# A change to a kernel

A Trainium2 kernel in raw Bass. Each change is traced through the code before it is run; then its result is given, and at the end why.

## The inputs

From the reference program:

~~~python
kernel_name = 'mk_xattn_ffn_d4_seqx_r8_4c4521'
~~~

The reference program's inputs, by name, type and shape:

~~~text
x: float32 [16, 56, 128]
ctx_1024: float32 [16, 1500, 128]
fside_1x16xSxS2_0: float32 [1, 16, 56, 1500]
mask_Bx1x1xS2_ff0: float32 [16, 1, 1, 1500]
L0_xattn_Wq: float32 [128, 128]
L0_xattn_bq: float32 [128]
L0_xattn_Wkv: float32 [128, 256]
L0_xattn_bkv: float32 [256]
L0_xattn_Wo: float32 [128, 128]
L0_xattn_bo: float32 [128]
L0_ffn_ln1_w: float32 [2, 128]
L0_ffn_ln1_b: float32 [2, 128]
L0_ffn_ln2_w: float32 [2, 128]
L0_ffn_ln2_b: float32 [2, 128]
L0_ffn_wq: float32 [2, 128, 128]
L0_ffn_wk: float32 [2, 128, 128]
L0_ffn_wv: float32 [2, 128, 128]
L0_ffn_wo: float32 [2, 128, 128]
L0_ffn_bq: float32 [2, 128]
L0_ffn_bk: float32 [2, 128]
L0_ffn_bv: float32 [2, 128]
L0_ffn_bo: float32 [2, 128]
L0_ffn_gate_w: float32 [2, 128, 8]
L0_ffn_gate_b: float32 [2, 8]
L0_ffn_e_w1: float32 [2, 8, 128, 512]
L0_ffn_e_b1: float32 [2, 8, 512]
L0_ffn_e_w2: float32 [2, 8, 512, 128]
L0_ffn_e_b2: float32 [2, 8, 128]
L1_xattn_ln_m_g: float32 [128]
L1_xattn_ln_m_b: float32 [128]
L1_xattn_ln_l_g: float32 [128]
L1_xattn_ln_l_b: float32 [128]
L1_xattn_Wq: float32 [128, 1024]
L1_xattn_Wkv: float32 [128, 2048]
L1_xattn_Wout: float32 [1024, 128]
L1_ffn_W1: float32 [512, 128]
L1_ffn_b1: float32 [512]
L1_ffn_W2: float32 [128, 512]
L1_ffn_b2: float32 [128]
L2_ffn_gate_w: float32 [128, 8]
L2_ffn_w1: float32 [8, 128, 512]
L2_ffn_w2: float32 [8, 512, 128]
L3_xattn_Wq: float32 [128, 1024]
L3_xattn_Wk: float32 [128, 1024]
L3_xattn_Wv: float32 [128, 1024]
L3_xattn_Wo: float32 [1024, 128]
L3_ffn_W_in: float32 [21840, 128]
L3_ffn_b_in: float32 [21840]
L3_ffn_W_out: float32 [128, 21840]
~~~

## The kernel

This version passes the check below. Parts that the changes do not touch are left out, as marked.

~~~python
from contextlib import ExitStack
import concourse.bass as bass
from concourse import mybir
F32 = mybir.dt.float32
F32R = mybir.dt.float32r
U32 = mybir.dt.uint32
ALU = mybir.AluOpType
ACT = mybir.ActivationFunctionType
X = mybir.AxisListType.X
B, S, D, SK = 16, 56, 128, 1500
H = 16
PAIRS, TP = B // 2, 2 * S
TOK = B * S
HALF = TOK // 2
HQ = H * S
KT = 125
# ... lines 17 to 21 left out
DMA = 16
class Signals:
    def __init__(self, nc, stage):
        self.nc, self.stage, self.stack, self.by_name = nc, stage, ExitStack(), {}
# ... lines 26 to 31 left out
        self.nc, self.dram = nc, dram
# ... lines 33 to 35 left out
    def stage(self, name):
        if self.old is not None:
            self.old.stack.close()
        self.old, self.now = self.now, Signals(self.nc, f"s{self.count}_{name}")
        self.count += 1
        return self.now
    def clear_old(self, eng):
        if self.old is not None:
            for sem in self.old.by_name.values():
                eng.sem_clear(sem)
# ... lines 46 to 57 left out
def alloc(c, stack):
    def sb(name, shape, dt=F32):
        return stack.enter_context(c.nc.sbuf_tensor(f"sb{c.count}_{name}", shape, dt))
    return sb
def stage_load(c):
    nc, d, sg = c.nc, c.dram, c.stage("load")
    with nc.Block() as block:
        @block.sync
        def _(sp):
            sp.dma_start(c.x[:], d["x"].rearrange("(t p) d -> p t d", p=TP)).then_inc(sg["loaded"], DMA)
            sp.dma_start(c.ident[:], d["ident"]).then_inc(sg["loaded"], DMA)
            sp.dma_start(c.ones[:], d["ones"]).then_inc(sg["loaded"], DMA)
            sp.wait_ge(sg["loaded"], 3 * DMA)
def stage_norm(c, src, dst, dst_t=None, affine=None):
    nc, d, sg = c.nc, c.dram, c.stage("norm")
    ps = c.ps
    with ExitStack() as st:
        sb = alloc(c, st)
# ... lines 76 to 83 left out
            def _(sp):
                c.clear_old(sp)
                if affine:
                    for n, name in enumerate(affine):
                        sp.dma_start(gb[:, n, :], name).then_inc(sg["affine_loaded"], DMA)
                    sp.wait_ge(sg["affine_loaded"], 2 * DMA)
# ... lines 90 to 114 left out
            def _(act):
                act.wait_ge(sg["var_ready"], 1)
                act.activation(std[:], var[:], ACT.Sqrt).then_inc(sg["std_ready"], 1)
            if dst_t is not None:
                @block.tensor
                def _(pe):
                    pe.wait_ge(sg["dst_ready"], 1)
                    for t in range(PAIRS):
                        last = pe.transpose(ps[:, t // 4, (t % 4) * TP:(t % 4 + 1) * TP], dst[:, t, :],
                                            c.ident[0:TP, 0:TP])
                    last.then_inc(sg["transposed"], 1)
def stage_fold(c, name, hd, zt, n_out, biased):
    nc, d, sg = c.nc, c.dram, c.stage("fold")
    ps = c.ps
    with ExitStack() as st:
        sb = alloc(c, st)
        w = {k: sb(f"{k}_{name}", [hd, H, D]) for k in ("wqT", "wkT", "wvT", "wo")}
        m = sb(f"m_{name}", [D, H, D])
        qk = sb(f"qk_{name}", [D, B, H, S])
# ... lines 134 to 208 left out
def stage_context_norm(c):
    nc, d, sg = c.nc, c.dram, c.stage("ctxnorm")
    ps = c.ps
    NT = SK // KT
    with ExitStack() as st:
        sb = alloc(c, st)
        raw = sb("cn_raw", [KT, 2, NT, D])
# ... lines 216 to 223 left out
        scale = sb("cn_scale", [KT, 2, NT])
# ... lines 225 to 228 left out
        with nc.Block() as block:
# ... lines 230 to 286 left out
            def _(act):
# ... lines 288 to 291 left out
                def pair(i, final):
                    for j in range(2):
                        act.wait_ge(sg["shift"], i * 2 + (j + 1))
                        act.wait_ge(sg[f"rows_stored_{j}"], i * DMA + DMA)
                        for t in range(NT):
                            last = act.activation(z[:, j, t, :], raw[:, j, t, :], ACT.Identity,
                                                  scale=scale[:, j, t:t + 1], bias=shift[:, j, t:t + 1])
# ... lines 299 to 303 left out
                        for q in range(4):
                            act.wait_ge(sg["transposed"], i * 8 + (4 * j + q + 1))
                            act.activation(zt[:, j, q * 375:(q + 1) * 375], ps[:, 4 * j + q, 0:375], ACT.Identity,
                                           scale=gb[:, 0:1], bias=gb[:, 1:2]).then_inc(sg["zt_ready"], 1)
# ... lines 308 to 320 left out
def stage_attention(c, name, n_in, scale, own_keys, side):
    nc, d, sg = c.nc, c.dram, c.stage(name)
    ps = c.ps
    widths = [KT] * (SK // KT) + ([S] if own_keys else [])
    NT = len(widths)
    NK = sum(widths)
    NKP = KT * NT
    chunks = [(k, 500) for k in range(0, SK, 500)] + ([(SK, S)] if own_keys else [])
    NC = len(chunks)
# ... lines 330 to 332 left out
    S_BANK, U_BANK, A_BANK = 0, 4, 6
    ctx_rows = d["ctx1"] if own_keys else d["ctx"]
    ctx_cols = d["ctx1T"] if own_keys else d["ctxT"]
# ... lines 336 to 338 left out
    def use_of(i, j, u):
        return i * PAIR_USES + (CH + 1 + j * (5 + CH) + u)
    def bank_of(j, u):
        return A_BANK + (CH + 1 + j * (5 + CH) + u) % 2
# ... lines 343 to 346 left out
    def spread(first):
# ... lines 348 to 354 left out
    def slot_of(j, k):
        return S_BANK + 2 * ((j * NT + k) % 2)
# ... lines 357 to 362 left out
    with ExitStack() as st:
        sb = alloc(c, st)
        ct = sb("ct", [D, NK])
        ct_hi = [sb(f"ct_hi{j}", [D, NKP], F32R) for j in range(2)]
        ct_lo = [sb(f"ct_lo{j}", [D, NKP], F32R) for j in range(2)]
        cn = [sb(f"cn{j}", [KT, NT, D]) for j in range(2)]
        qf = sb("qf", [D, HQ])
        q_hi = [sb(f"q_hi{j}", [D, HQ], F32R) for j in range(2)]
        q_lo = [sb(f"q_lo{j}", [D, HQ], F32R) for j in range(2)]
        part_max = sb("part_max", [TP, H // 2, NC])
# ... lines 373 to 376 left out
        negsel = sb("negsel", [16, H // 2, TP])
# ... lines 378 to 381 left out
        u_norm = sb("u_norm", [D, H, TP])
        y_sb = sb("y_sb", [TP, D])
        if side:
            side_rows = sb("side_rows", [TP, H // 2, SK])
            side_cols = sb("side_cols", [KT, NT, HQ])
            mask_rows = sb("mask_rows", [D, SK], F32R)
# ... lines 388 to 396 left out
        with nc.Block() as block:
            @block.sync
            def _(sp):
                c.clear_old(sp)
                sp.dma_start(negsel[:], d["negsel"]).then_inc(sg["constants"], DMA)
                def load_t(n):
                    sp.dma_start(ct[:], ctx_cols[n]).then_inc(sg["t_loaded"], DMA)
                    sp.dma_start(qf[:], d["qk"][n]).then_inc(sg["t_loaded"], DMA)
                def load_n(n, j):
# ... lines 406 to 448 left out
            def _(pe):
                pe.sem_inc(sg["p_applied"], P_BUFS)
                pe.sem_inc(sg["a_full"], GRANTED)
                pe.sem_inc(sg["a_read"], GRANTED)
                for what in ("u_read", "sum_full", "p_ready", "u_made") + (("side_added",) if side else ()):
                    pe.sem_inc(sg[what], 1)
                def maxima(i, j, u, nj, hp, m):
                    k0, kn = chunks[m]
# ... lines 457 to 462 left out
                    last.then_inc(sg["a_full"], 1)
                def turn_maxima(i, j, u, n):
                    pe.wait_ge(sg["max_parts_ready"], n + 1)
                    pe.wait_ge(sg["a_read"], use_of(i, j, u - 1))
                    pe.transpose(ps[0:16, bank_of(j, u), 0:TP], max_parts[:], c.ident[0:TP, 0:TP]).then_inc(sg["a_full"], 1)
                def score(i, j, k, first, a):
                    n = batch(i, j)
                    if a == 0:
                        if k == 0:
                            pe.wait_ge(sg["parts_made"], n + 1)
                        if not (first and j == 0 and k < 2):
                            pe.wait_ge(sg["side_added"] if side else sg["p_ready"], n * NT + k)
# ... lines 475 to 480 left out
                    if k == 0 and a == 0:
                        pe.wait_ge(sg["a_read"], use_of(i, j, GRANTED if first and j == 0 else 0))
# ... lines 483 to 485 left out
                def apply(i, j, k, a):
                    n = batch(i, j)
                    kn = widths[k]
# ... lines 489 to 493 left out
                    last = pe.matmul(ps[:, U_BANK + a, 0:HALF], cn[j][0:kn, k, :],
                                     p_buf[buf_of(j, k)][0:kn, a * HALF:(a + 1) * HALF],
                                     start=(k == 0), stop=(k == NT - 1))
                    if a == 1:
                        last.then_inc(sg["p_applied"], 1)
                def total(i, j, n):
                    pe.wait_ge(sg["p_summed"], n * NT + P_BUFS)
                    pe.wait_ge(sg["a_read"], use_of(i, j, 0))
                    for a in range(2):
                        pe.matmul(ps[:, bank_of(j, a), 0:HALF], c.ones[0:KT, :], p_sum[:, a * HALF:(a + 1) * HALF],
                                  start=True, stop=True).then_inc(sg["a_full"], 1)
# ... lines 505 to 515 stand in the diff
                    pe.wait_ge(sg["constants"], (2 if side else 1) * DMA)
                    pe.wait_ge(sg["rows_loaded_0"], N_LOADS * DMA)
                    for u, (hp, m) in enumerate(todo):
                        maxima(0, 0, u + GRANTED - (CH + 1), 0, hp, m)
                    turn_maxima(0, 0, CH + GRANTED - (CH + 1), 0)
                def pair(i, first, final):
                    for j in range(2):
                        n = batch(i, j)
                        start, ahead = first and j == 0, not (final and j == 1)
                        for k in range(NT):
# ... lines 526 to 530 left out
                            score(i, j, k, first, 0)
                            if k == Y_AT and j == 0 and not first:
                                project(i)
                            if ahead and k == min(plan[j]):
                                pe.wait_ge(sg["high_made"], n + 2)
                                pe.wait_ge(sg["a_read"], use_of(i, j, first_chunk(j)))
                                if side:
# ... lines 538 to 555 left out
                def epilogue():
                    for a in range(2):
                        apply(PAIRS - 1, 1, NT - 1, a)
                    pe.wait_ge(sg["a_read"], use_of(PAIRS - 1, 1, 2))
                    pe.sem_inc(sg["a_full"], CH + 1)
                    pe.sem_inc(sg["a_read"], CH + 1)
# ... lines 562 to 565 left out
            def _(act):
# ... lines 567 to 585 left out
                def pair(i, first, final):
                    for j in range(2):
                        n = batch(i, j)
                        start, ahead = first and j == 0, not (final and j == 1)
                        for k in range(NT):
                            kn = widths[k]
# ... lines 592 to 614 left out
            def _(pool):
                pool.sem_inc(sg["p_summed"], P_BUFS)
                def pair(i, first, final):
                    for j in range(2):
                        n = batch(i, j)
                        for k in range(1, NT):
                            kn = widths[k]
# ... lines 622 to 634 left out
            def _(dve):
# ... lines 636 to 638 left out
                def split_q_low(n, j):
                    dve.tensor_tensor(q_lo[j][:], qf[:], q_hi[j][:].bitcast(F32), ALU.subtract).then_inc(
                        sg["parts_made"], 1)
                def read_maxima(i, j, u, hp, m):
                    k0, kn = chunks[m]
                    bank = bank_of(j, u)
                    dve.wait_ge(sg["a_full"], use_of(i, j, u + 1))
                    if side:
                        dve.wait_ge(sg["a_read"], use_of(i, j, u))
                        dve.sem_inc(sg["chunk_seen"], 1)
                        dve.tensor_tensor_reduce(scratch[:, 0:kn], ps[0:TP, bank, 0:kn], side_rows[:, hp, k0:k0 + kn],
                                                 1.0, -3.0e38, ALU.add, ALU.max,
                                                 part_max[:, hp, m:m + 1]).then_inc(sg["a_read"], 1)
                    else:
                        dve.tensor_reduce(part_max[:, hp, m:m + 1], ps[0:TP, bank, 0:kn], X, ALU.max).then_inc(
                            sg["a_read"], 1)
                def finish_maxima(i, j, u, n, nj):
                    dve.wait_ge(sg["a_read"], use_of(i, j, u))
                    dve.tensor_reduce(row_max[:], part_max[:], X, ALU.max).then_inc(sg["row_max"], 1)
# ... lines 658 to 661 left out
                    dve.tensor_tensor(max_parts[:, H // 2:H], row_max[:], max_hi[:].bitcast(F32),
                                      ALU.subtract).then_inc(sg["max_parts_ready"], 1)
                    bank = bank_of(j, u)
                    dve.wait_ge(sg["a_full"], use_of(i, j, u + 1))
                    dve.tensor_tensor(neg_max[nj][0:16, :].rearrange("p (a c) -> p a c", a=H // 2),
                                      ps[0:16, bank:bank + 1, 0:TP].to_broadcast([16, H // 2, TP]), negsel[:],
                                      ALU.mult).then_inc(sg["a_read"], 1)
                def invert(i, j, n, quarter):
                    if quarter == 0:
                        dve.wait_ge(sg["a_read"], use_of(i, j, 2))
                    cols = slice(quarter * HQ // 4, (quarter + 1) * HQ // 4)
                    dve.reciprocal(recip[:, cols], recip[:, cols]).then_inc(sg["inverted"], 1)
                def normalise(j, n):
                    dve.wait_ge(sg["inverted"], n * 4)
                    dve.wait_ge(sg["u_read"], n + 1)
                    u = u_norm[:, :, (1 - j) * S:(2 - j) * S]
                    dve.tensor_tensor(u, u, recip[:].rearrange("p (h q) -> p h q", q=S), ALU.mult).then_inc(
# ... lines 679 to 688 stand in the diff
                            dve.memset(ct_hi[j][:, NK:NKP].bitcast(F32), 0.0)
                            dve.memset(ct_lo[j][:, NK:NKP].bitcast(F32), 0.0)
                    for j in range(2):
                        dve.memset(neg_max[j][:].bitcast(F32), 0.0)
                    if side:
                        dve.memset(mask_rows[:].bitcast(F32), 0.0)
                    dve.memset(ones_r[:].bitcast(F32), 1.0).then_inc(sg["ones_made"], 1)
                    dve.wait_ge(sg["ones_made"], 1)
                    split_low(0, 0)
                    split_q_low(0, 0)
                    dve.wait_ge(sg["constants"], (2 if side else 1) * DMA)
                    for u, (hp, m) in enumerate(todo):
                        read_maxima(0, 0, u + GRANTED - (CH + 1), hp, m)
                    finish_maxima(0, 0, CH + GRANTED - (CH + 1), 0, 0)
                    if side:
                        dve.wait_ge(sg["side_cols_loaded"], DMA)
                def pair(i, first, final):
                    for j in range(2):
                        n = batch(i, j)
                        start, ahead = first and j == 0, not (final and j == 1)
                        for k in range(NT):
# ... lines 710 to 715 left out
                            if side:
# ... lines 717 to 719 left out
                                src = ps[0:KT, slot_of(j, k):slot_of(j, k) + 2, :]
                                dve.tensor_tensor(two(p_buf[buf_of(j, k)][:]), halves(src), two(side_cols[:, k, :]),
                                                  ALU.add).then_inc(sg["side_added"], 1)
                            if k in (1, 2) and not start:
                                invert(i, j, n, 2 * k - 2)
                                invert(i, j, n, 2 * k - 1)
                            if k == NORM_AT:
                                if not start:
                                    normalise(j, n)
# ... lines 729 to 731 left out
                                split_q_low(n + 1, 1 - j)
                            for u, chunk in coming:
                                read_maxima(i, j, u, *chunk)
                            if k == NT - 1 and ahead:
                                finish_maxima(i, j, first_chunk(j) + CH, n + 1, 1 - j)
                def epilogue():
                    for quarter in range(4):
                        invert(PAIRS, 0, B, quarter)
# ... lines 740 to 745 stand in the diff
        @block.sync
        def _(sp):
            c.clear_old(sp)
            sp.dma_start(y[:], d["y"].rearrange("t p d -> p t d")).then_inc(sg["y_loaded"], DMA)
            sp.wait_ge(sg["y_loaded"], DMA)
        @block.vector
        def _(dve):
            dve.wait_ge(sg["y_loaded"], DMA)
            dve.tensor_tensor(c.x[:], c.x[:], y[:], ALU.add).then_inc(sg["x_added"], 1)
            if biased:
                dve.wait_ge(sg["x_added"], 1)
                dve.tensor_tensor(c.x[:], c.x[:], c.ybias[:].unsqueeze(1).to_broadcast([TP, PAIRS, D]),
                                  ALU.add).then_inc(sg["x_added"], 1)
def stage_store(c):
    nc, d, sg = c.nc, c.dram, c.stage("store")
    with nc.Block() as block:
        @block.sync
        def _(sp):
            c.clear_old(sp)
            sp.dma_start(d["out"].rearrange("(t p) d -> p t d", p=TP), c.x[:]).then_inc(sg["stored"], DMA)
            sp.wait_ge(sg["stored"], DMA)
def stage_own_keys(c, z, zt):
    nc, d, sg = c.nc, c.dram, c.stage("own")
    with nc.Block() as block:
        @block.sync
        def _(sp):
            c.clear_old(sp)
            for j in range(2):
                rows = d["ctx1"][:, SK:SK + S, :].rearrange("(t j) q d -> j q t d", j=2)
                sp.dma_start(rows[j], z[j * S:(j + 1) * S, :, :]).then_inc(sg["stored"], DMA)
            sp.dma_start(d["ctx1T"][:, :, SK:SK + S].rearrange("b p q -> p b q"),
                         zt[:].rearrange("p (b q) -> p b q", q=S)).then_inc(sg["stored"], DMA)
            sp.wait_ge(sg["stored"], 3 * DMA)
def stage_qkv(c, layer, zt, q_t, k_t, v_ext, wo, wo_bias):
    nc, d, sg = c.nc, c.dram, c.stage("qkv")
    ps = c.ps
    with ExitStack() as st:
        sb = alloc(c, st)
# ... lines 784 to 788 left out
            def _(sp):
                c.clear_old(sp)
                for k in ("wq", "wk", "wv"):
                    sp.dma_start(w[k][:], d[f"f0_{k}"][layer]).then_inc(sg["weights"], DMA)
                sp.dma_start(wo[:], d["f0_wo"][layer]).then_inc(sg["weights"], DMA)
                sp.dma_start(bqk[:], d["f0_bqk"][layer]).then_inc(sg["weights"], DMA)
                sp.dma_start(bvo[:], d["f0_bvo"][layer:layer + 1]).then_inc(sg["weights"], DMA)
# ... lines 796 to 811 left out
            def _(act):
                act.wait_ge(sg["weights"], 6 * DMA)
                act.wait_ge(sg["qk_product"], 1)
                act.activation(two(q_t[:]), halves(ps[:, 0:2, :]), ACT.Identity, bias=bqk[:, 0:1]).then_inc(sg["q_ready"], 1)
                act.wait_ge(sg["qk_product"], 2)
                act.activation(two(k_t[:]), halves(ps[:, 2:4, :]), ACT.Identity, bias=bqk[:, 1:2]).then_inc(sg["k_ready"], 1)
# ... lines 818 to 826 left out
def stage_self_attention(c, r, q_t, k_t, v_ext, wo, wo_bias):
    nc, d, sg = c.nc, c.dram, c.stage("self")
    ps = c.ps
    S_BANK, T_BANK, O_BANK, Y_BANK = 0, 4, 6, 7
    G = 4
    with ExitStack() as st:
        sb = alloc(c, st)
# ... lines 834 to 851 left out
        with nc.Block() as block:
            @block.sync
            def _(sp):
                c.clear_old(sp)
                sp.dma_start(head_of[:], d["head_of"]).then_inc(sg["masks"], DMA)
                sp.dma_start(causal[:], d["causal"]).then_inc(sg["masks"], DMA)
# ... lines 858 to 867 left out
            def _(pe):
# ... lines 869 to 889 left out
                def project(n):
                    pe.wait_ge(sg["o_t_ready"], n)
                    pe.matmul(ps[0:TP, Y_BANK, D:2 * D], o_t[:], wo[:], start=True, stop=True).then_inc(
                        sg["y_product"], 1)
# ... lines 894 to 940 left out
            def _(dve):
                def mask(n):
# ... lines 943 to 963 left out
                def add_y(n, i):
                    dve.wait_ge(sg["y_product"], n)
                    rt = r[:, bass.ts(i, 1), :]
                    dve.tensor_tensor(rt, rt, ps[0:TP, Y_BANK:Y_BANK + 1, D:2 * D], ALU.add).then_inc(
                        sg["y_added_or_start"], 1)
# ... lines 969 to 985 left out
    nc, d, sg = c.nc, c.dram, c.stage("top2")
    ps = c.ps
    with ExitStack() as st:
        sb = alloc(c, st)
# ... lines 990 to 1004 left out
            def _(sp):
                c.clear_old(sp)
                sp.dma_start(gw[:], gate_w).then_inc(sg["weights"], DMA)
                sp.dma_start(gb[:], gate_b).then_inc(sg["weights"], DMA)
                sp.dma_start(earlier[:], d["earlier"]).then_inc(sg["weights"], DMA)
# ... lines 1010 to 1020 left out
            def _(act):
                act.wait_ge(sg["less_max"], 1)
                act.activation(ex[:], ex[:], ACT.Exp).then_inc(sg["exp_done"], 1)
# ... lines 1024 to 1051 left out
    nc, d, sg = c.nc, c.dram, c.stage("cap")
    ps = c.ps
    with ExitStack() as st:
        sb = alloc(c, st)
        gw = sb("gw", [D, E])
        same = sb("same", [TP, TP])
        before = sb("before", [TP, TP])
# ... lines 1059 to 1069 left out
            def _(sp):
                c.clear_old(sp)
                sp.dma_start(gw[:], d["f2_gate_w"]).then_inc(sg["weights"], DMA)
                sp.dma_start(same[:], d["same"]).then_inc(sg["weights"], DMA)
                sp.dma_start(before[:], d["before"]).then_inc(sg["weights"], DMA)
# ... lines 1075 to 1089 left out
            def _(act):
                act.wait_ge(sg["less_max"], 1)
                act.activation(pr[:], pr[:], ACT.Exp).then_inc(sg["exp_done"], 1)
# ... lines 1093 to 1127 left out
def stage_experts(c, ht, acc, cw, w1, w2, b1=None, b2=None):
    nc, d, sg = c.nc, c.dram, c.stage("experts")
    ps = c.ps
    F = DFF // 128
    with ExitStack() as st:
        sb = alloc(c, st)
# ... lines 1134 to 1140 left out
        UP, DOWN = 0, 4
# ... lines 1142 to 1244 left out
    nc, sg = c.nc, c.stage("add")
    with nc.Block() as block:
        @block.sync
        def _(sp):
            c.clear_old(sp)
        @block.vector
        def _(dve):
            dve.tensor_tensor(dst[:], dst[:], src[:], ALU.add).then_inc(sg["added"], 1)
# ... lines 1253 to 1255 left out
        sb = alloc(c, st)
# ... lines 1257 to 1274 left out
def layer1_ffn(c):
    with ExitStack() as st:
        sb = alloc(c, st)
# ... lines 1278 to 1280 left out
        nc, d, sg = c.nc, c.dram, c.stage("ternary")
        ps = c.ps
# ... lines 1283 to 1290 left out
        with nc.Block() as block:
            @block.sync
            def _(sp):
                c.clear_old(sp)
                sp.dma_start(w[0][:], d["f1_w1T"]).then_inc(sg["weights"], DMA)
                sp.dma_start(w[1][:], d["f1_w2T"].rearrange("p f d -> p (f d)")).then_inc(sg["weights"], DMA)
                sp.dma_start(b1[:], d["f1_b1"]).then_inc(sg["weights"], DMA)
                sp.dma_start(b2[:], d["f1_b2"]).then_inc(sg["weights"], DMA)
# ... lines 1299 to 1340 left out
            def _(act):
                act.wait_ge(sg["weights"], 4 * DMA)
                for f in range(F):
                    act.wait_ge(sg["up_full"], f + 1)
                    bank = 2 * (f % 3)
                    act.activation(two(g[:, f, :]), halves(ps[:, bank:bank + 2, :]), ACT.Gelu,
                                   bias=b1[:, f:f + 1]).then_inc(sg["gelu_done"], 1)
def layer2_attention(c):
    with ExitStack() as st:
        sb = alloc(c, st)
# ... lines 1351 to 1353 left out
        nc, d, sg = c.nc, c.dram, c.stage("a2")
        ps = c.ps
# ... lines 1356 to 1362 left out
        def slot(bank, t, n=TP):
# ... lines 1364 to 1366 left out
            def _(sp):
                c.clear_old(sp)
                sp.dma_start(k_rows[:], d["own_rows"]).then_inc(sg["loaded"], DMA)
                sp.dma_start(k_cols[:], d["own_cols"]).then_inc(sg["loaded"], DMA)
                sp.dma_start(causal[:], d["causal"]).then_inc(sg["loaded"], DMA)
# ... lines 1372 to 1387 left out
            def _(act):
                act.wait_ge(sg["less_max"], 1)
                act.activation(sc[:], sc[:], ACT.Exp).then_inc(sg["exp_done"], 1)
                act.wait_ge(sg["p_turned"], 1)
                act.activation(p_t[:].rearrange("p (a t) k -> p a (t k)", a=2), ps[0:TP, 2:4, 0:HALF], ACT.Copy).then_inc(
                    sg["p_t_ready"], 1)
# ... lines 1394 to 1417 left out
        sb = alloc(c, st)
# ... lines 1419 to 1425 left out
    nc, d, sg = c.nc, c.dram, c.stage("mask")
    with ExitStack() as st:
        sb = alloc(c, st)
# ... lines 1429 to 1433 left out
            def _(sp):
                c.clear_old(sp)
                sp.dma_start(m[:], d["mask"]).then_inc(sg["loaded"], DMA)
                sp.wait_ge(sg["low"], 1)
                sp.dma_start(d["mask_parts"][:, 0, :], hi[:].bitcast(F32)).then_inc(sg["stored"], DMA)
                sp.dma_start(d["mask_parts"][:, 1, :], lo[:].bitcast(F32)).then_inc(sg["stored"], DMA)
                sp.wait_ge(sg["stored"], 2 * DMA)
            @block.vector
            def _(dve):
                dve.wait_ge(sg["loaded"], DMA)
                dve.tensor_copy(hi[:], m[:]).then_inc(sg["high"], 1)
                dve.wait_ge(sg["high"], 1)
                dve.tensor_tensor(lo[:], m[:], hi[:].bitcast(F32), ALU.subtract).then_inc(sg["low"], 1)
# ... lines 1447 to 1451 left out
        sb = alloc(c, st)
        z = sb("z", [TP, PAIRS, D])
        stage_norm(c, c.x, z)
        nc, d, sg = c.nc, c.dram, c.stage("tree")
# ... lines 1456 to 1476 left out
            def _(sp):
                c.clear_old(sp)
                sp.dma_start(platform[:], d["platform"]).then_inc(sg["constants"], DMA)
                sp.dma_start(fan_less[:], d["fan_less"]).then_inc(sg["constants"], DMA)
# ... lines 1481 to 1572 left out
def program(nc, d):
    with ExitStack() as st:
        c = Core(nc, d)
        sb = alloc(c, st)
        c.x = sb("x", [TP, PAIRS, D])
        c.ident = sb("ident", [128, 128])
        c.ones = sb("ones", [128, 128])
        c.ybias = sb("ybias", [TP, D])
        c.ps = st.enter_context(nc.psum_tensor("ps", [128, 8, 512], F32))
        stage_load(c)
        def attend(name, hd, scale, latents=False, side=False):
            with ExitStack() as inner:
                n_prod = alloc(c, inner)(f"n_{name}", [D, H, D])
                with ExitStack() as prep:
                    z = alloc(c, prep)(f"z_{name}", [TP, PAIRS, D])
                    zt = alloc(c, prep)(f"zt_{name}", [D, TOK])
                    if latents:
                        stage_norm(c, c.x, z, None)
                        stage_norm(c, z, z, zt, affine=(d["ln_l_g"], d["ln_l_b"]))
                        stage_own_keys(c, z, zt)
# ... lines 1593 to 1600 stand in the diff
        if LAST >= 3:
            stage_context_norm(c)
            attend("a1", 64, 64 ** -0.5, latents=True)
        if LAST >= 4:
            layer1_ffn(c)
        if LAST >= 5:
            layer2_attention(c)
        if LAST >= 6:
            layer2_ffn(c)
        if LAST >= 7:
            stage_mask(c)
            attend("a3", 64, 1.0, side=True)
# ... lines 1613 to 1615 left out
def kernel(**a):
# ... lines 1617 to 1629 left out
    ctx = a["ctx_1024"]
# ... lines 1631 to 1654 left out
    side = a["fside_1x16xSxS2_0"]
    put("side_rows", side.reshape(H // 2, TP, SK).transpose(1, 0, 2))
    put("side_cols", side.reshape(HQ, SK // KT, KT).transpose(2, 1, 0))
    mask = a["mask_Bx1x1xS2_ff0"].reshape(B, SK)
# ... lines 1659 to 1678 left out
    own = ctx[:, :S, :]
# ... lines 1680 to 1693 left out
    before = same & (r[None, :] < r[:, None])
# ... lines 1695 to 1703 left out
    dram = {k: nc.dram_tensor(k, v.shape, _mybir.dt.from_np(v.dtype), kind="ExternalInput").ap() for k, v in ins.items()}
    dram["qk"] = nc.dram_tensor("qk", (B, D, HQ), F32, kind="Internal").ap()
    dram["y"] = nc.dram_tensor("y", (PAIRS, TP, D), F32, kind="Internal").ap()
    dram["ctx1"] = nc.dram_tensor("ctx1", (B, SK + S, D), F32, kind="Internal").ap()
    dram["ctx1T"] = nc.dram_tensor("ctx1T", (B, D, SK + S), F32, kind="Internal").ap()
    dram["mask_parts"] = nc.dram_tensor("mask_parts", (B, 2, SK), F32, kind="Internal").ap()
    dram["out"] = nc.dram_tensor("out", (TOK, D), F32, kind="ExternalOutput").ap()
# ... lines 1711 to 1713 left out
~~~

## The check

Each version is built for the chip and then run in the instruction-level simulator with its race detector on. The run must end, and the outputs must be finite and agree with the reference within bounds. A version can fail by a data race, a semaphore race, a deadlock, NaN or inf, wrong values, a read of memory that it has not written, or a refusal by the build. The simulator fills memory that was never written with NaN and refuses most reads of bytes that still belong to an earlier tile.

## Change 1, to the kernel above

~~~diff
--- before.py
+++ after.py
@@ -505,11 +505,10 @@
                 def project(i):
                     pe.wait_ge(sg["u_made"], i * 2 + 1)
                     pe.wait_ge(sg["a_read"], use_of(i, 0, 2))
-                    for a in range(2):
-                        for h in range(H):
-                            last = pe.matmul(ps[0:TP, bank_of(0, 2 + a), 0:64], u_norm[:, h, :],
-                                             n_in[:, h, a * 64:(a + 1) * 64], start=(h == 0), stop=(h == H - 1))
-                        last.then_inc(sg["a_full"], 1)
+                    for h in range(H):
+                        last = pe.matmul(ps[0:TP, bank_of(0, 2), 0:D], u_norm[:, h, :], n_in[:, h, :],
+                                         start=(h == 0), stop=(h == H - 1))
+                    last.then_inc(sg["a_full"], 2)
                 def prologue():
                     pe.wait_ge(sg["high_made"], 1)
                     pe.wait_ge(sg["ones_made"], 1)
@@ -679,10 +678,8 @@
                         sg["u_made"], 1)
                 def read_y(i):
                     dve.wait_ge(sg["y_sb_free"], i)
-                    for a in range(2):
-                        dve.wait_ge(sg["a_full"], use_of(i, 0, 3 + a))
-                        dve.tensor_copy(y_sb[:, a * 64:(a + 1) * 64], ps[0:TP, bank_of(0, 2 + a), 0:64]).then_inc(
-                            sg["a_read"], 1)
+                    dve.wait_ge(sg["a_full"], use_of(i, 0, 4))
+                    dve.tensor_copy(y_sb[:], ps[0:TP, bank_of(0, 2), 0:D]).then_inc(sg["a_read"], 2)
                 def prologue():
                     for j in range(2):
                         if NKP > NK:
@@ -740,6 +737,351 @@
                     normalise(0, B)
                     read_y(PAIRS)
                 emit(dve, prologue, pair, epilogue)
+def stage_row_attention(c, name, n_in, scale, own_keys, side):
+    nc, d, sg = c.nc, c.dram, c.stage(name)
+    ps = c.ps
+    NK = SK + (S if own_keys else 0)
+    NT = -(-NK // KT)
+    NKP = NT * KT
+    chunks = [(0, 390), (390, 390), (780, 388), (1168, 388)] if own_keys else [(0, 500), (500, 500), (1000, 500)]
+    NC = len(chunks)
+    pieces = [(0, 4), (4, 8), (8, NT)]
+    NP = len(pieces)
+    R = 4
+    GROUPS = 2 * B
+    AHEAD = 2
+    BEHIND = 2
+    P_SLOTS, T_BUFS = 8, 3
+    SCORE_BANK, SCORE_BANKS = 0, 3
+    TURN_BANK, U_BANK, MISC_BANK = 3, 5, 7
+    QW = R * TP
+    ctx_rows = d["ctx1"] if own_keys else d["ctx"]
+    ctx_cols = d["ctx1T"] if own_keys else d["ctxT"]
+    LOADS_N = 2 if own_keys else 1
+    def chunks_at(s):
+        g, k = divmod(s + AHEAD + NT, NT)
+        if 0 <= g < GROUPS:
+            for ci in range(R * NC):
+                if ci * NT // (R * NC) == k:
+                    yield g, ci // NC, ci % NC
+    def pieces_at(s):
+        for g in (s // NT, s // NT + 1, s // NT + 2):
+            for r in range(R):
+                for j in range(NP):
+                    last_chunk = (r * NC + NC - 1) * NT // (R * NC)
+                    if 0 <= g < GROUPS and (g - 1) * NT - AHEAD + last_chunk + 1 + j == s:
+                        yield g, r, j
+    def chunk_no(g, r, m):
+        return (g * R + r) * NC + m
+    def piece_no(g, r, j):
+        return (g * R + r) * NP + j
+    def piece_cols(j):
+        return pieces[j][0] * KT, min(pieces[j][1] * KT, NK)
+    def exps_of_tile(g, k):
+        j = next(j for j in range(NP) if k < pieces[j][1])
+        return max(piece_no(g, r, jj) for r in range(R) for jj in range(j + 1)) + 1 if j == NP - 1 else \
+            piece_no(g, R - 1, j) + 1
+    def score_start(g):
+        return (g - 1) * NT - AHEAD
+    FIRST, LAST_SLOT = score_start(0), GROUPS * NT + BEHIND + 6
+    def split_t_at(s):
+        for n in range(B):
+            at = (FIRST, -4)[n] if n < 2 else score_start(2 * n - 2) + 4
+            if n == 0 and s == FIRST:
+                for m in range(NC + 1):
+                    yield n, m
+            elif n and 0 <= s - at < NC + 1:
+                yield n, s - at
+    with ExitStack() as st:
+        sb = alloc(c, st)
+        ct_hi = [sb(f"ct_hi{j}", [D, NK], F32R) for j in range(2)]
+        ct_lo = [sb(f"ct_lo{j}", [D, NK], F32R) for j in range(2)]
+        q_hi = [sb(f"q_hi{j}", [D, HQ], F32R) for j in range(2)]
+        q_lo = [sb(f"q_lo{j}", [D, HQ], F32R) for j in range(2)]
+        cn = [sb(f"cn{j}", [KT, NT, D]) for j in range(2)]
+        raw = sb("raw", [D, NT * D])
+        p = [sb(f"p{u}", [TP, NKP]) for u in range(P_SLOTS)]
+        pt = [sb(f"pt{b}", [KT, QW]) for b in range(T_BUFS)]
+        part_max = sb("part_max", [TP, P_SLOTS, NC])
+        less_max = sb("less_max", [TP, P_SLOTS])
+        part_sum = sb("part_sum", [TP, 2, R, NP])
+        total = sb("total", [TP, R])
+        inverse = sb("inverse", [TP, R])
+        select = sb("select", [R, R, TP])
+        spread = sb("spread", [D, QW])
+        minus = sb("minus", [D, D])
+        scaled = [sb(f"scaled{b}", [D, QW]) for b in range(2)]
+        u_norm = sb("u_norm", [D, H, TP])
+        if side:
+            side_rows = sb("side_rows", [TP, H // 2, SK])
+            mask_rows = sb("mask_rows", [TP, SK])
+        else:
+            zeros = sb("zeros", [TP, 390])
+        def block_of(g, r):
+            return (g % 2) * R + r
+        def slot_of(g, r):
+            return (g * R + r) % P_SLOTS
+        with nc.Block() as block:
+            @block.sync
+            def _(sp):
+                c.clear_old(sp)
+                def load_t(n):
+                    j = n % 2
+                    if n >= 2:
+                        sp.wait_ge(sg["scored"], chunk_no(2 * n - 2, 0, 0))
+                        sp.wait_ge(sg["t_low"], (NC + 1) * (n - 1))
+                    sp.dma_start(q_lo[j][:].bitcast(F32), d["qk"][n]).then_inc(sg["t_loaded"], DMA)
+                    if n:
+                        sp.wait_ge(sg["t_low"], (NC + 1) * n)
+                    sp.dma_start(raw[:, 0:NK], ctx_cols[n]).then_inc(sg["t_loaded"], DMA)
+                def load_n(n):
+                    j = n % 2
+                    if n >= 2:
+                        sp.wait_ge(sg["applied"], (2 * n - 2) * NT)
+                    sp.dma_start(cn[j][:, 0:SK // KT, :],
+                                 ctx_rows[n, 0:SK, :].rearrange("(t p) d -> p t d", p=KT)).then_inc(
+                        sg[f"n_loaded_{j}"], DMA)
+                    if own_keys:
+                        if n == 0:
+                            sp.wait_ge(sg["cleared"], 1)
+                        sp.dma_start(cn[j][0:S, NT - 1, :], ctx_rows[n, SK:SK + S, :]).then_inc(
+                            sg[f"n_loaded_{j}"], DMA)
+                def load_mask(n):
+                    if n:
+                        sp.wait_ge(sg["biased"], piece_no(2 * n, 0, 0))
+                    sp.dma_start(mask_rows[:], d["mask"][n:n + 1, :].to_broadcast([TP, SK])).then_inc(
+                        sg["mask_loaded"], DMA)
+                load_t(0)
+                if side:
+                    load_mask(0)
+                    for hp in range(H // 2):
+                        sp.dma_start(side_rows[:, hp, :], d["side_rows"][:, hp, :]).then_inc(sg[f"side_{hp}"], DMA)
+                        if hp == 2:
+                            sp.dma_start(select[:], d["negsel"][0:R, 0:R, :]).then_inc(sg["constants"], DMA)
+                            load_n(0)
+                            load_t(1)
+                else:
+                    sp.dma_start(select[:], d["negsel"][0:R, 0:R, :]).then_inc(sg["constants"], DMA)
+                    load_n(0)
+                    load_t(1)
+                load_n(1)
+                if side:
+                    load_mask(1)
+                for n in range(2, B):
+                    load_t(n)
+                    load_n(n)
+                    if side:
+                        load_mask(n)
+            @block.tensor
+            def _(pe):
+                def score(g, r, m):
+                    n, q = g // 2, chunk_no(g, r, m)
+                    j, bank = n % 2, SCORE_BANK + q % SCORE_BANKS
+                    if g % 2 == 0 and r == 0:
+                        pe.wait_ge(sg["t_high"], (NC + 1) * n + m + 2)
+                        pe.wait_ge(sg["t_low"], (NC + 1) * n + m + 2)
+                    if q >= SCORE_BANKS:
+                        pe.wait_ge(sg["seen"], q - SCORE_BANKS + 1)
+                    k0, kn = chunks[m]
+                    out = ps[0:TP, bank, 0:kn]
+                    rows = slice(block_of(g, r) * TP, (block_of(g, r) + 1) * TP)
+                    pe.matmul(out, q_hi[j][:, rows], ct_hi[j][:, k0:k0 + kn], start=True, stop=False)
+                    pe.matmul(out, q_lo[j][:, rows], ct_hi[j][:, k0:k0 + kn], start=False, stop=False)
+                    pe.matmul(out, q_hi[j][:, rows], ct_lo[j][:, k0:k0 + kn], start=False, stop=True).then_inc(
+                        sg["scored"], 1)
+                def turn(s):
+                    g, k = divmod(s, NT)
+                    pe.wait_ge(sg["exp_done"], exps_of_tile(g, k))
+                    if s >= 2:
+                        pe.wait_ge(sg["pt_ready"], s - 1)
+                    for r in range(R):
+                        last = pe.transpose(ps[0:KT, TURN_BANK + s % 2, r * TP:(r + 1) * TP],
+                                            p[slot_of(g, r)][:, k * KT:(k + 1) * KT], c.ident[0:TP, 0:TP])
+                    last.then_inc(sg["turned"], 1)
+                def apply(s):
+                    g, k = divmod(s, NT)
+                    j, b = (g // 2) % 2, s % T_BUFS
+                    if k == 0:
+                        if g % 2 == 0:
+                            pe.wait_ge(sg[f"n_loaded_{j}"], LOADS_N * DMA * (g // 4 + 1))
+                        if g >= 2:
+                            pe.wait_ge(sg["u_made"], g - 1)
+                    pe.wait_ge(sg["pt_ready"], s + 1)
+                    pe.matmul(ps[:, U_BANK + g % 2, 0:QW], cn[j][:, k, :], pt[b][:], start=(k == 0),
+                              stop=(k == NT - 1)).then_inc(sg["applied"], 1)
+                def turn_inverse(g):
+                    pe.wait_ge(sg["inverted"], g + 1)
+                    if g % 4 == 0 and g:
+                        pe.wait_ge(sg["y_read"], g // 4)
+                    elif g:
+                        pe.wait_ge(sg["scaled_ready"], g)
+                    pe.transpose(ps[0:R, MISC_BANK, 0:TP], inverse[:], c.ident[0:TP, 0:TP]).then_inc(
+                        sg["inverse_turned"], 1)
+                def spread_inverse(g):
+                    pe.wait_ge(sg["spread_ready"], g + 1)
+                    pe.matmul(ps[:, MISC_BANK, 0:QW], minus[:], spread[:], start=True, stop=True).then_inc(
+                        sg["inverse_spread"], 1)
+                def project(t):
+                    pe.wait_ge(sg["u_made"], 4 * t + 4)
+                    pe.wait_ge(sg["scaled_ready"], 4 * t + 4)
+                    for h in range(H):
+                        last = pe.matmul(ps[0:TP, MISC_BANK, 0:D], u_norm[:, h, :], n_in[:, h, :],
+                                         start=(h == 0), stop=(h == H - 1))
+                    last.then_inc(sg["y_product"], 1)
+                for s in range(FIRST, LAST_SLOT):
+                    g, k = divmod(s, NT)
+                    if 0 <= s < GROUPS * NT:
+                        turn(s)
+                    for x in chunks_at(s):
+                        score(*x)
+                    if 0 <= s - BEHIND < GROUPS * NT:
+                        apply(s - BEHIND)
+                    if k == 3 and g >= 4 and g % 4 == 0:
+                        project(g // 4 - 1)
+                    if 0 <= g < GROUPS and k == 5:
+                        turn_inverse(g)
+                    if 0 <= g < GROUPS and k == 7:
+                        spread_inverse(g)
+            @block.scalar
+            def _(act):
+                def split_t(n, m):
+                    j = n % 2
+                    if m == 0:
+                        act.wait_ge(sg["t_loaded"], 2 * DMA * (n + 1))
+                        if n >= 2:
+                            act.wait_ge(sg["scored"], chunk_no(2 * n - 2, 0, 0))
+                        act.activation(q_hi[j][:], q_lo[j][:].bitcast(F32), ACT.Copy).then_inc(sg["t_high"], 1)
+                    else:
+                        k0, kn = chunks[m - 1]
+                        act.activation(ct_hi[j][:, k0:k0 + kn], raw[:, k0:k0 + kn], ACT.Copy).then_inc(sg["t_high"], 1)
+                def copy_turned(s):
+                    b = s % T_BUFS
+                    act.wait_ge(sg["turned"], s + 1)
+                    if s >= T_BUFS:
+                        act.wait_ge(sg["applied"], s - T_BUFS + 1)
+                    act.activation(pt[b][:], ps[0:KT, TURN_BANK + s % 2, 0:QW], ACT.Copy).then_inc(sg["pt_ready"], 1)
+                def exponent(g, r, j):
+                    u = slot_of(g, r)
+                    act.wait_ge(sg["max_ready"], g * R + r + 1)
+                    k0, k1 = piece_cols(j)
+                    act.activation(p[u][:, k0:k1], p[u][:, k0:k1], ACT.Exp, bias=less_max[:, u:u + 1],
+                                   accum_out=part_sum[:, g % 2, r, j:j + 1]).then_inc(sg["exp_done"], 1)
+                def copy_scaled(g):
+                    act.wait_ge(sg["inverse_spread"], g + 1)
+                    if g >= 2:
+                        act.wait_ge(sg["u_made"], g - 1)
+                    act.activation(scaled[g % 2][:], ps[:, MISC_BANK, 0:QW], ACT.Copy).then_inc(sg["scaled_ready"], 1)
+                for s in range(FIRST, LAST_SLOT):
+                    g, k = divmod(s, NT)
+                    for x in split_t_at(s):
+                        split_t(*x)
+                    if 0 <= s < GROUPS * NT:
+                        copy_turned(s)
+                    for x in pieces_at(s):
+                        exponent(*x)
+                    if 0 <= g < GROUPS and k == 8:
+                        copy_scaled(g)
+            if side:
+                @block.gpsimd
+                def _(pool):
+                    for g in range(GROUPS):
+                        n = g // 2
+                        for r in range(R):
+                            hp = block_of(g, r)
+                            for j in range(NP):
+                                if r == 0 and j == 0 and g % 2 == 0:
+                                    pool.wait_ge(sg["mask_loaded"], DMA * (n + 1))
+                                if n == 0 and j == 0:
+                                    pool.wait_ge(sg[f"side_{hp}"], DMA)
+                                if g >= 2:
+                                    pool.wait_ge(sg["turned"], (g - 2) * NT + pieces[j][1])
+                                k0, k1 = piece_cols(j)
+                                pool.tensor_tensor(p[slot_of(g, r)][:, k0:k1], side_rows[:, hp, k0:k1],
+                                                   mask_rows[:, k0:k1], ALU.add).then_inc(sg["biased"], 1)
+            @block.vector
+            def _(dve):
+                def split_t(n, m):
+                    j = n % 2
+                    dve.wait_ge(sg["t_high"], (NC + 1) * n + m + 1)
+                    if m == 0:
+                        dve.tensor_tensor(q_lo[j][:], q_lo[j][:].bitcast(F32), q_hi[j][:].bitcast(F32),
+                                          ALU.subtract).then_inc(sg["t_low"], 1)
+                    else:
+                        k0, kn = chunks[m - 1]
+                        dve.tensor_tensor(ct_lo[j][:, k0:k0 + kn], raw[:, k0:k0 + kn],
+                                          ct_hi[j][:, k0:k0 + kn].bitcast(F32), ALU.subtract).then_inc(sg["t_low"], 1)
+                def maximum(g, r, m):
+                    q, u = chunk_no(g, r, m), slot_of(g, r)
+                    k0, kn = chunks[m]
+                    dve.wait_ge(sg["scored"], q + 1)
+                    if side:
+                        dve.wait_ge(sg["biased"], piece_no(g, r, m) + 1)
+                        added = p[u][:, k0:k0 + kn]
+                    else:
+                        if g >= 2:
+                            dve.wait_ge(sg["turned"], (g - 2) * NT + min(-(-(k0 + kn) // KT), NT))
+                        added = zeros[:, 0:kn]
+                    dve.tensor_tensor_reduce(p[u][:, k0:k0 + kn], ps[0:TP, SCORE_BANK + q % SCORE_BANKS, 0:kn], added,
+                                             scale, -3.0e38, ALU.add, ALU.max,
+                                             part_max[:, u, m:m + 1]).then_inc(sg["seen"], 1)
+                    if m == NC - 1:
+                        dve.wait_ge(sg["seen"], q + 1)
+                        dve.tensor_reduce(less_max[:, u:u + 1], part_max[:, u, :], X, ALU.max, negate=True).then_inc(
+                            sg["max_ready"], 1)
+                def invert(g):
+                    dve.wait_ge(sg["exp_done"], piece_no(g, R - 1, NP - 1) + 1)
+                    if g:
+                        dve.wait_ge(sg["inverted"], g)
+                    dve.tensor_reduce(total[:], part_sum[:, g % 2, :, :], X, ALU.add).then_inc(sg["totalled"], 1)
+                    dve.wait_ge(sg["totalled"], g + 1)
+                    if g:
+                        dve.wait_ge(sg["inverse_turned"], g)
+                    dve.reciprocal(inverse[:], total[:]).then_inc(sg["inverted"], 1)
+                def make_spread(g):
+                    dve.wait_ge(sg["inverse_turned"], g + 1)
+                    dve.tensor_tensor(spread[0:R, :].rearrange("p (a c) -> p a c", a=R),
+                                      ps[0:R, MISC_BANK:MISC_BANK + 1, 0:TP].to_broadcast([R, R, TP]), select[:],
+                                      ALU.mult).then_inc(sg["spread_ready"], 1)
+                def normalise(g):
+                    dve.wait_ge(sg["applied"], (g + 1) * NT)
+                    dve.wait_ge(sg["scaled_ready"], g + 1)
+                    if g >= 4 and g % 4 == 0:
+                        dve.wait_ge(sg["y_product"], g // 4)
+                    half, own = (g // 2) % 2, (g % 2) * 2 * R
+                    dve.tensor_tensor(u_norm[:, own:own + 2 * R, half * S:(half + 1) * S],
+                                      ps[:, U_BANK + g % 2, 0:QW].rearrange("p (h q) -> p h q", q=S),
+                                      scaled[g % 2][:].rearrange("p (h q) -> p h q", q=S), ALU.mult).then_inc(
+                        sg["u_made"], 1)
+                def add_y(t):
+                    dve.wait_ge(sg["y_product"], t + 1)
+                    dve.tensor_tensor(c.x[:, t, :], c.x[:, t, :], ps[0:TP, MISC_BANK, 0:D], ALU.add).then_inc(
+                        sg["y_read"], 1)
+                for j in range(2):
+                    if own_keys:
+                        dve.memset(cn[j][:, NT - 1, :], 0.0)
+                if own_keys:
+                    for u in range(P_SLOTS):
+                        dve.memset(p[u][:, NK:NKP], 0.0)
+                if not side:
+                    dve.memset(zeros[:], 0.0)
+                dve.memset(spread[:], 0.0)
+                dve.memset(minus[:], -1.0).then_inc(sg["cleared"], 1)
+                dve.wait_ge(sg["cleared"], 1)
+                dve.wait_ge(sg["constants"], DMA)
+                for s in range(FIRST, LAST_SLOT):
+                    g, k = divmod(s, NT)
+                    for x in split_t_at(s):
+                        split_t(*x)
+                    for x in chunks_at(s):
+                        maximum(*x)
+                    if k == 2 and 1 <= g <= GROUPS:
+                        normalise(g - 1)
+                    if k == 4 and g >= 4 and g % 4 == 0:
+                        add_y(g // 4 - 1)
+                    if 0 <= g < GROUPS and k == 3:
+                        invert(g)
+                    if 0 <= g < GROUPS and k == 6:
+                        make_spread(g)
 def stage_add_y(c, biased):
     nc, d, sg = c.nc, c.dram, c.stage("addy")
     with nc.sbuf_tensor(f"y_all{c.count}", [TP, PAIRS, D], F32) as y, nc.Block() as block:
@@ -1593,8 +1935,12 @@
                     else:
                         stage_norm(c, c.x, z, zt)
                     stage_fold(c, name, hd, zt, n_prod, biased=(name == "a0"))
-                stage_attention(c, name, n_prod, scale, latents, side)
-            stage_add_y(c, biased=(name == "a0"))
+                if name == "a0":
+                    stage_attention(c, name, n_prod, scale, latents, side)
+                else:
+                    stage_row_attention(c, name, n_prod, scale, latents, side)
+            if name == "a0":
+                stage_add_y(c, biased=True)
         attend("a0", D // H, (D // H) ** -0.5)
         if LAST >= 2:
             layer0_ffn(c)
~~~

### Trace

1. Hunks in order.
 - `project`: two 64-column groups become one 128-column group in `bank_of(0, 2)`, with `a_full` +2.
 - `read_y`: one copy of `ps[0:TP, bank_of(0, 2), 0:D]`, `a_read` +2.
 - New `stage_row_attention`: tiles `ct_hi/lo`, `q_hi/lo`, `cn`, `raw`, `p`, `pt` and others. Banks 0-2 hold scores, 3-4 turns, 5-6 U, 7 misc. About 25 new semaphores.
 - `attend`: a0 keeps `stage_attention` and `stage_add_y`; a1 and a3 use the new stage.

2. Does the merged projection keep its counts? `project` waits `a_read >= use_of(i, 0, 2)`, so uses 0 and 1 have been read, and use 0 is the last one in the same bank. The +2 takes `a_full` to `use_of(i, 0, 4)`, exactly the value `read_y` awaits. The copy's +2 restores `a_read`. The output is 128 fp32 columns, 512 bytes, within one bank. The Trainium skill's overview gives compute increments as 1, but its statement does not name a refusal of 2. Small doubt only.

3. Space for a1, NT=13, NK=1556, NKP=1625: ct 24896, q 14336, cn 13312, raw 6656, p 52000, pt 5376, u_norm 7168, zeros 1560, the rest about 7970. That is about 133 KB, plus 13.8 KB outside. For a3: ct 24000, q 14336, cn 12288, raw 6144, p 48000, pt 5376, side 48000, mask 6000, the rest about 15 KB, and 13.8 KB outside, near 193 KB against about 213 KB. Both fit.

4. PSUM operands: scores write at most 500 columns, turns 448, U 448, misc 448. Each fits one bank. GpSimd touches only `p`, `side_rows` and `mask_rows`, all SBUF. Legal.

5. Score banks. Chunk q uses bank q%3 and waits `seen >= q-2`, so chunk 3 waits for chunk 0's reduction. Turn bank s%2 waits `pt_ready >= s-1`, the copy of s-2. U bank g%2 waits `u_made >= g-1`, so `normalise(g-2)` is done. All closed by those waits.

6. Misc bank 7, group 4: `project(0)` at k=3 waits `scaled_ready >= 4`; `add_y(0)` follows at k=4; `turn_inverse(4)` waits `y_read >= 1`; `make_spread` waits `inverse_turned >= 5`; `spread_inverse` waits `spread_ready >= 5`. For g=5, `turn_inverse` waits `scaled_ready >= 5`. Ordered throughout.

7. Exp order, a1. The last chunks of rows 0..3 fall at k = 2, 5, 8, 12, so pieces fall at 1,2,3 / 4,5,6 / 7,8,9 / 11,12,13 relative to (g-1)NT. The count therefore rises in `piece_no` order. `turn(gNT)` needs piece (g,3,0), issued at gNT-2. No cycle. Tile 8 needs all 12, issued by gNT.

8. Reuse of `p`, 8 slots, two groups. Chunk m=3 of row 0 of group g is at slot (g-1)NT-2+2 and waits `turned >= (g-1)NT`, met by earlier turns. In a3 the pool waits `(g - 2) * NT + pieces[j][1]`, and the vector engine waits `biased` for the same 500 columns. Padding columns NK:NKP are zeroed once and never overwritten, since `piece_cols` stops at NK. `cn`'s tail rows are zeroed before `cleared`.

9. Values. `select` is the 4x4 corner of `negsel`; multiplied by the turned inverse and then by `minus`, the two negative signs cancel if `negsel` is a negative selector (its host lines are left out). Heads `own:own+8` and half `(g//2)%2` fill `u_norm` for pair t before `project(t)`. The last trip, g=32, k=3 and 4, is inside LAST_SLOT for both stages (423 and 391 are the last slots). Scale is applied before the maximum.

10. Now the loads, one semaphore `t_loaded`. `load_t(0)` issues q_lo[0] (+16) and raw for n=0 (+16). The scalar engine waits `act.wait_ge(sg["t_loaded"], 2 * DMA * (n + 1))`, that is 32, and then reads `q_lo[0]` and `raw`. What can issue before that wait is met?

11. After `load_t(0)` in a1, SP issues `select`, then `load_n(0)`, whose only wait is `cleared >= 1`, coming from memsets. Then `load_t(1)` runs: `if n >= 2` is false, so `sp.dma_start(q_lo[j][:].bitcast(F32), d["qk"][n]).then_inc(sg["t_loaded"], DMA)` is issued with no wait at all. Only after it comes `wait_ge(sg["t_low"], (NC + 1) * n)`. Nothing between makes SP wait for raw of n=0.

12. So three DMAs, 48 in total, can be in flight on `t_loaded` while a wait for 32 stands. q_lo[0] and q_lo[1] together give 32 with raw (6224 bytes per partition, against 3584) not landed; partial counts mix as well. The Trainium skill's DMA page says completion is not FIFO per issuing engine, and that two in-flight DMAs sharing a semaphore let the wait pass early. The scalar engine would then read `raw` in the ct_hi copies at m=1 while its DMA still writes, or before it has. Its m>=1 copies have no other wait on the load.

13. Do later trips have it too? `load_t(2)` waits `scored >= chunk_no(2,0,0)` = 32. Scoring chunk 31 needs `seen >= 29`, and the vector engine reaches those chunks only after `split_t(1, m)` at slots -4..0, which needs `t_high` for n=1 and so raw of n=1 landed. Later trips close by that chain. The first trip has no such chain. In a3, `load_t(1)` follows side rows 0..2, again without a wait on raw.

14. Other shared counts: `n_loaded_j` is split by parity, and `load_n(2)` waits `applied >= 2*NT`, past the read of batch 0. `mask_loaded` is gated by `biased >= piece_no(2n,0,0)`. `side_{hp}` is separate for each row block. These hold.

15. Deadlock check: SP blocks in `load_t(1)` on `t_low >= NC+1`, fed by `split_t(0, ·)`, which needs t_loaded, constants and cleared, all issued earlier. `load_t(3)` sits behind `load_n(2)` (applied 2NT, slot 2NT+1), while split 3 comes at 3NT+2. No cycle.

16. Weighing: the arithmetic, slots and banks hold under tracing. The one break is the wait for 32 on `t_loaded`, which q_lo[1]'s increment can help to meet in the first trip of a1. It is a semaphore race first, with unordered access to `raw` as its consequence. The doubt left is whether the detector treats DMAs of one queue as finishing in order; if it does, the version would pass. Forecast: a semaphore race.

Verdict before the run: it fails with a semaphore race (chance of passing: 42 in 100).

### Result

The version failed with a semaphore race.

~~~text
SemaphoreRace: Activation (I-12891) waits for semaphore $153 s24_a1_t_loaded >= 32, which can be met by SP (I-6915) (incremented it to 16), SP (I-6916) (incremented it to 32) and also by SP (I-6916) (incremented it to 32), SP (I-6921) (incremented it to 48): on hardware the wait may pass after either.
~~~

## Trying a fix

Steps 11 and 12 found it. I-6915 and I-6916 are the q and raw loads of `load_t(0)`, I-6921 the ungated q load of `load_t(1)`, and I-12891 the `t_loaded` wait for 32. The q load must follow the preceding batch's two completions.

~~~diff
--- before.py
+++ after.py
@@ -831,4 +831,6 @@
                         sp.wait_ge(sg["scored"], chunk_no(2 * n - 2, 0, 0))
                         sp.wait_ge(sg["t_low"], (NC + 1) * (n - 1))
+                    if n:
+                        sp.wait_ge(sg["t_loaded"], 2 * DMA * n)
                     sp.dma_start(q_lo[j][:].bitcast(F32), d["qk"][n]).then_inc(sg["t_loaded"], DMA)
                     if n:
~~~

For n = 1 the sync engine waits for 32, so the third increment follows both that the scalar engine's wait counts. Later batches get the same order, in a1 and a3 alike. The awaited loads are already issued and need no later work, so no cycle arises. No space or semaphore is added. The remaining risk is a second fault in the long new stage that this race hid. Chance of passing: 82 in 100.

The patched version passed the check.

The pass confirms that the wait for `2 * DMA * n` cures the race: the `q_lo[1]` load now starts after both earlier loads have landed. For n of 2 and above the order already stood by step 13, so the wait adds nothing there. The patch keeps the whole change and gives up only the overlap of the `q_lo[1]` load with the first two. The printed loaders show no other place to mend. The patched version was not run on a chip.

## Why change 1 failed

The rule is in the Trainium skill's DMA page: completion is not FIFO per issuing engine, and two DMAs in flight on one semaphore can fill each other's count. A wait is safe from an increment that is ordered after it, or after the increments that it counted. The third load had neither order in the first trip. Before the change a1 did not run this loader. By that page a chip could read stale bytes too; not run.

The trace in hindsight. The forecast was right. Steps 10 to 12 decided it, and they hold: a wait for 32, three loads of 16 and, between them, no SP wait on a load; the one SP wait there, for `cleared`, rests on memsets. Step 12 worked out the pair `q_lo[0]` and `q_lo[1]` with `raw` missing. The message prints the pair `raw` and `q_lo[1]` with `q_lo[0]` missing; both follow from the same missing order. Step 9 rested on the unseen contents of `negsel`, "if `negsel` is a negative selector". The result settles the doubt of step 16 for this wait: the checker does not take the increments of these DMAs of one queue as landing in order. The pass of the patched version bears out, for the simulator, the +2 increments of step 2 and the sign in step 9. The numbers of step 13, 32 and 29, agree with the code.

To carry over. When a new loader puts several DMAs on one semaphore, list for the first trips every DMA that can be issued before each wait is met, above all where a guard such as `if n >= 2` skips the loader's wait. If another subset of those increments also reaches the awaited value, and the further increment is ordered neither after the wait nor after the increments that it counted, the wait does not show which data landed.
